# A change to a kernel

A Trainium2 kernel in raw Bass for eight cores. Each change is traced through the code before it is run; then its result is given, and at the end why.

## The inputs

From the reference program:

~~~python
kernel_name = 'mk_recurrent_d1_jaxref_r8_26de62'
~~~

The reference program's inputs, by name, type and shape, before any split over the cores:

~~~text
L0_attn_hidden_states: float32 [2, 1024, 512]
L0_attn_up_w: float32 [128, 512]
L0_attn_gate_w: float32 [128, 512]
L0_attn_local_point: float32 [128]
L0_attn_local_approx_output: float32 [512, 128]
L0_attn_fuse_weight: float32 [512, 128, 6]
L0_attn_discount_factor: float32 [6]
L0_attn_ffn_gate_w: float32 [1248, 512]
L0_attn_ffn_up_w: float32 [1248, 512]
L0_attn_ffn_down_w: float32 [512, 1248]
L0_ffn_gate_t: int32 [1792, 512]
L0_ffn_up_t: int32 [1792, 512]
L0_ffn_down_t: int32 [512, 1792]
L0_ffn_gate_s: float32 [1792]
L0_ffn_up_s: float32 [1792]
L0_ffn_down_s: float32 [512]
~~~

## The kernel

This version passes the check below.

~~~python
import math
from contextlib import ExitStack
import concourse.bass as bass
from concourse import mybir
P = 128
F32 = mybir.dt.float32
F32R = mybir.dt.float32r
F16 = mybir.dt.float16
I32 = mybir.dt.int32
ALU = mybir.AluOpType
ACT = mybir.ActivationFunctionType
CORES = 8
ALL_ROWS = 2048
ROWS = ALL_ROWS // CORES
RT = ROWS // P
H = 512
KT = H // P
S = 128
G = 6
FA, FB = 1792, 1248
JA = FA // P
JB = (FB + P - 1) // P
CW = KT * P
CHUNK = 3 * CW
GATE, UP, DOWN = PARTS = tuple(slice(i * CW, (i + 1) * CW) for i in range(3))
ORDER = "BBABABAABAABABAABAABAAAB"
UNITS = len(ORDER)
NTH = [ORDER[:u].count(ORDER[u]) for u in range(UNITS)]
UNIT_A = [u for u in range(UNITS) if ORDER[u] == "A"]
UNIT_B = [u for u in range(UNITS) if ORDER[u] == "B"]
assert len(UNIT_A) == JA and len(UNIT_B) == JB
RAW = 6
INTS = 4
WD = 4
WB = 4
HB = 3
WARM = 20
SPLIT = 2
TERM_AFTER = {u: n // 2 for n, u in enumerate(UNIT_A) if n % 2 == 0}
FUSE_AFTER = {u: n // 2 for n, u in enumerate(UNIT_A) if n % 2 == 1}
XS = 2.0 ** 11
HALF = H // 2
EPS = 1e-5
KEEP = 2.5
RESULTS = ((0, slice(0, H)), (1, slice(0, HALF)), (1, slice(HALF, H)))
GSC, USC, LP, DISC = 0, JA, 2 * JA, 2 * JA + 1
VEC = 2 * JA + 1 + G
def build(nc, x, wA, wB, wlocal, wfuse, vec, dscale, out):
    with ExitStack() as ctx:
        def sb(name, shape, dt):
            return ctx.enter_context(nc.sbuf_tensor(name, shape, dt))
        def psum(name):
            return ctx.enter_context(nc.psum_tensor(name, [P, 512], F32))
        def sem(name):
            return ctx.enter_context(nc.semaphore(name))
        xrow = sb("xrow", [P, RT, H], F32)
        xn = sb("xn", [P, RT, H], F32)
        res = xn
        xhi = sb("xhi", [P, KT, ROWS], F32R)
        xlo = sb("xlo", [P, KT, ROWS], F32R)
        xhi16 = sb("xhi16", [P, KT, ROWS], F16)
        xlo16 = sb("xlo16", [P, KT, ROWS], F16)
        bn = sb("bn", [P, RT, 6], F32)
        mv = sb("mv", [P, RT, 2], F32)
        negm = sb("negm", [P, 1], F32)
        rstd = sb("rstd", [P, RT], F32)
        eps = sb("eps", [P, 1], F32)
        unused = sb("unused", [P, 2], F32)
        ident = sb("ident", [P, P], F32)
        idle = sb("idle", [P, ROWS], F16)
        raw = sb("raw", [P, RAW, CHUNK], F32)
        wint = sb("wint", [P, INTS, 2 * CW], F16)
        wdown = sb("wdown", [P, WD, CW], F32R)
        whi = sb("whi", [P, WB, CHUNK], F32R)
        wlo = sb("wlo", [P, WB, CHUNK], F32R)
        lraw = sb("lraw", [P, 2 * CW], F32)
        lhi = sb("lhi", [P, 2 * CW], F32R)
        llo = sb("llo", [P, 2 * CW], F32R)
        fraw = sb("fraw", [P, G + 1, H], F32)
        fhi = sb("fhi", [P, G + 1, H], F32R)
        flo = sb("flo", [P, G + 1, H], F32R)
        vecs = sb("vecs", [P, VEC], F32)
        em = sb("em", [P, G], F32)
        euler = sb("euler", [P, G], F32)
        minus = sb("minus", [P, G], F32)
        dsb = sb("dsb", [P, H], F32)
        sg = sb("sg", [P, 2, ROWS], F32)
        h32 = sb("h32", [P, 2, ROWS], F32)
        hhi = sb("hhi", [P, HB, ROWS], F32R)
        hlo = sb("hlo", [P, HB, ROWS], F32R)
        up = sb("up", [P, 2, ROWS], F32)
        delta = sb("delta", [P, ROWS], F32)
        near = sb("near", [P, ROWS], F32)
        thi = sb("thi", [P, G + 1, ROWS], F32R)
        tlo = sb("tlo", [P, G + 1, ROWS], F32R)
        g = lraw[:, :].rearrange("p (i h) -> p i h", i=RT)
        late = sb("late", [P, HALF], F32)
        pair = [(psum(f"gate{i}"), psum(f"up{i}")) for i in range(2)]
        acc_a = [psum(f"acc_a{i}") for i in range(RT)]
        acc_b = [psum(f"acc_b{i}") for i in range(RT)]
        last_bank = pair[1][0]
        s_x = [sem(f"s_x{i}") for i in range(RT)]
        s_vec = sem("s_vec")
        s_ds = sem("s_ds")
        s_local = [sem(f"s_local{i}") for i in range(2)]
        s_fuse = [sem(f"s_fuse{m}") for m in range(G + 1)]
        s_part = [[sem(f"s_part{u}_{p}") for p in range(3)] for u in range(SPLIT)]
        s_raw = [sem(f"s_raw{i}") for i in range(RAW)]
        s_out = [sem(f"s_out{i}") for i in range(RT + 1)]
        s_eps = sem("s_eps")
        s_idle = sem("s_idle")
        s_xhi16 = sem("s_xhi16")
        s_xlo16 = sem("s_xlo16")
        s_scales = sem("s_scales")
        s_zero = sem("s_zero")
        s_id = sem("s_id")
        s_bn = sem("s_bn")
        s_ag = sem("s_ag")
        s_sd = sem("s_sd")
        s_neg = sem("s_neg")
        s_rs = sem("s_rs")
        s_xn = [sem(f"s_xn{i}") for i in range(RT)]
        s_T = sem("s_T")
        s_xhi = sem("s_xhi")
        s_xlo = sem("s_xlo")
        s_lhi = sem("s_lhi")
        s_llo = sem("s_llo")
        s_em = sem("s_em")
        s_pow = sem("s_pow")
        s_fhi = sem("s_fhi")
        s_flo = sem("s_flo")
        s_int = sem("s_int")
        s_wdown = sem("s_wdown")
        s_whi = sem("s_whi")
        s_wlo = sem("s_wlo")
        s_gate = sem("s_gate")
        s_up = sem("s_up")
        s_silu = sem("s_silu")
        s_free = sem("s_free")
        s_hhi = sem("s_hhi")
        s_hlo = sem("s_hlo")
        s_down = sem("s_down")
        s_dve = sem("s_dve")
        s_term = sem("s_term")
        s_ascaled = sem("s_ascaled")
        s_g = sem("s_g")
        s_s = sem("s_s")
        s_res = sem("s_res")
        block = ctx.enter_context(nc.Block())
        def banks(u):
            return pair[(u + 1) % 2]
        def landed(u, part):
            if u < SPLIT:
                return s_part[u][part], 16
            return s_raw[u % RAW], 16 * (u // RAW + (u % RAW >= SPLIT))
        def turned(i):
            return acc_b[i][:, :].rearrange("p (k r) -> p k r", k=KT)
        @block.sync
        def _(sp):
            def source(u):
                n = NTH[u]
                return (wA if ORDER[u] == "A" else wB)[:, n * CHUNK:(n + 1) * CHUNK]
            def target(u):
                to = raw[:, u % RAW, :]
                return to.bitcast(I32) if ORDER[u] == "A" else to
            for i in range(RT):
                sp.dma_start(xrow[:, i, :], x[i * P:(i + 1) * P, :]).then_inc(s_x[i], 16)
            for n in range(2):
                part = slice((1 - n) * CW, (2 - n) * CW)
                sp.dma_start(lraw[:, part], wlocal[:, part]).then_inc(s_local[n], 16)
            for u in range(SPLIT):
                for p, part in enumerate(PARTS):
                    sp.dma_start(target(u)[:, part], source(u)[:, part]).then_inc(s_part[u][p], 16)
            for u in range(SPLIT, UNITS):
                before = u - RAW
                if before >= 0:
                    if ORDER[before] == "A":
                        sp.wait_ge(s_int, NTH[before] + 1)
                        sp.wait_ge(s_wdown, NTH[before] + 1)
                    else:
                        sp.wait_ge(s_wlo, 3 * NTH[before] + 3)
                sp.dma_start(target(u), source(u)).then_inc(s_raw[u % RAW], 16)
                if u in FUSE_AFTER:
                    m = FUSE_AFTER[u]
                    sp.dma_start(fraw[:, m, :], wfuse[:, m * H:(m + 1) * H]).then_inc(s_fuse[m], 16)
            sp.dma_start(dsb[:, :], dscale).then_inc(s_ds, 16)
            for n, (i, cols) in enumerate(RESULTS):
                sp.wait_ge(s_res, n + 1)
                sp.dma_start(out[i * P:(i + 1) * P, cols], res[:, i, cols]).then_inc(s_out[n], 16)
            for n in range(len(RESULTS)):
                sp.wait_ge(s_out[n], 16)
        @block.gpsimd
        def _(pool):
            pool.memset(ident[:, :], 0.0).then_inc(s_zero, 1)
            pool.wait_ge(s_zero, 1)
            pool.affine_select(out=ident[:, :], in_=ident[:, :], compare_op=ALU.not_equal, fill=1.0, base=0,
                               pattern=[[-1, P]], channel_multiplier=1).then_inc(s_id, 1)
            pool.memset(euler[:, :], math.e).then_inc(s_pow, 1)
            pool.wait_ge(s_neg, 1)
            pool.wait_ge(s_rs, 1)
            pool.tensor_scalar(xn[:, 0, :], xrow[:, 0, :], negm[:, 0:1], rstd[:, 0:1], ALU.add, ALU.mult)\
                .then_inc(s_xn[0], 1)
            for n in range(2):
                part = slice((1 - n) * CW, (2 - n) * CW)
                pool.wait_ge(s_local[n], 16)
                pool.tensor_scalar(lhi[:, part], lraw[:, part], 1.0, 1.0, ALU.mult, ALU.mult).then_inc(s_lhi, 1)
            pool.wait_ge(s_vec, 16)
            pool.tensor_scalar(minus[:, :], vecs[:, DISC:DISC + G], -1.0, 1.0, ALU.mult, ALU.mult).then_inc(s_pow, 1)
            pool.wait_ge(s_pow, 2)
            pool.tensor_tensor(minus[:, 1:G], minus[:, 1:G], vecs[:, DISC:DISC + G - 1], ALU.add).then_inc(s_pow, 1)
            pool.wait_ge(s_pow, 3)
            pool.tensor_tensor(em[:, :], euler[:, :], minus[:, :], ALU.pow).then_inc(s_em, 1)
        @block.scalar
        def _(act):
            def integers_down(u):
                a = NTH[u]
                act.wait_ge(*landed(u, 2))
                if a >= WD:
                    act.wait_ge(s_down, UNIT_A[a - WD] + 1)
                act.activation(wdown[:, a % WD, :], raw[:, u % RAW, DOWN].bitcast(I32), ACT.Copy).then_inc(s_wdown, 1)
            def weights_high(u, p):
                b = NTH[u]
                act.wait_ge(*landed(u, p))
                if b >= WB and p == 0:
                    act.wait_ge(s_down, UNIT_B[b - WB] + 1)
                act.activation(whi[:, b % WB, PARTS[p]], raw[:, u % RAW, PARTS[p]], ACT.Copy).then_inc(s_whi, 1)
            def fuse_high(m):
                act.wait_ge(s_fuse[m], 16)
                act.activation(fhi[:, m, :], fraw[:, m, :], ACT.Copy).then_inc(s_fhi, 1)
            act.dma_start(vecs[:, :], vec).then_inc(s_vec, 16)
            act.wait_ge(s_eps, 1)
            act.activation(unused[:, 0:1], eps[:, :], ACT.Sqrt)
            for i in range(RT):
                act.wait_ge(s_ag, i + 1)
                act.activation(rstd[:, i:i + 1], mv[:, i, 1:2], ACT.Sqrt, bias=eps[:, 0:1]).then_inc(s_sd, 1)
                if i == 0:
                    act.activation(negm[:, :], mv[:, 0, 0:1], ACT.Copy, scale=-1.0).then_inc(s_neg, 1)
            for i in range(RT):
                act.wait_ge(s_T, i + 1)
                act.activation(xhi[:, :, i * P:(i + 1) * P], turned(i), ACT.Copy).then_inc(s_xhi, 1)
            act.activation(unused[:, 1:2], eps[:, :], ACT.Silu)
            weights_high(0, 0)
            weights_high(0, 1)
            for i in range(RT):
                act.wait_ge(s_xlo, i + 1)
                act.activation(xhi16[:, :, i * P:(i + 1) * P], turned(i), ACT.Copy, scale=XS).then_inc(s_xhi16, 1)
            weights_high(0, 2)
            for p in range(3):
                weights_high(1, p)
            act.wait_ge(s_scales, 2)
            for u in range(UNITS):
                coming = ORDER[u + 2] if u + 2 < UNITS else None
                act.wait_ge(s_gate, u + 2)
                act.activation(sg[:, u % 2, :], banks(u)[0][:, 0:ROWS], ACT.Silu,
                               scale=vecs[:, GSC + NTH[u]:GSC + NTH[u] + 1] if ORDER[u] == "A" else 1.0).then_inc(s_silu, 1)
                if coming == "B":
                    weights_high(u + 2, 0)
                act.wait_ge(s_free, u + 2)
                if u >= HB:
                    act.wait_ge(s_down, u - HB + 1)
                act.activation(hhi[:, u % HB, :], h32[:, u % 2, :], ACT.Copy).then_inc(s_hhi, 1)
                if coming == "A":
                    integers_down(u + 2)
                if coming == "B":
                    weights_high(u + 2, 1)
                    weights_high(u + 2, 2)
                if u in FUSE_AFTER:
                    fuse_high(FUSE_AFTER[u])
            for i in range(RT):
                act.wait_ge(s_ascaled, i + 1)
                act.activation(g[:, i, :], g[:, i, :], ACT.Silu).then_inc(s_g, 1)
        @block.vector
        def _(dve):
            steps = [0]
            def link(ins):
                steps[0] += 1
                ins.then_inc(s_dve, 1)
                dve.wait_ge(s_dve, steps[0])
            def stats(i):
                dve.wait_ge(s_x[i], 16)
                dve.bn_stats(bn[:, i, :], xrow[:, i, :]).then_inc(s_bn, 1)
            def aggregate(i):
                dve.wait_ge(s_bn, i + 1)
                dve.bn_aggr(mv[:, i, :], bn[:, i, :]).then_inc(s_ag, 1)
            def inverse(i):
                dve.wait_ge(s_sd, i + 1)
                dve.reciprocal(rstd[:, i:i + 1], rstd[:, i:i + 1]).then_inc(s_rs, 1)
            def local_low(n):
                part = slice((1 - n) * CW, (2 - n) * CW)
                dve.wait_ge(s_lhi, n + 1)
                dve.tensor_tensor(llo[:, part], lraw[:, part], lhi[:, part].bitcast(F32), ALU.subtract).then_inc(s_llo, 1)
            def weights_low(u, p):
                b, part = NTH[u], PARTS[p]
                if b >= WB and p == 0:
                    dve.wait_ge(s_down, UNIT_B[b - WB] + 1)
                dve.wait_ge(s_whi, 3 * b + p + 1)
                dve.tensor_tensor(wlo[:, b % WB, part], raw[:, u % RAW, part], whi[:, b % WB, part].bitcast(F32),
                                  ALU.subtract).then_inc(s_wlo, 1)
            def integers(u):
                a = NTH[u]
                dve.wait_ge(*landed(u, 1))
                if a >= INTS:
                    dve.wait_ge(s_up, UNIT_A[a - INTS] + 2)
                dve.tensor_scalar(wint[:, a % INTS, :], raw[:, u % RAW, 0:2 * CW].bitcast(I32), 1.0, None, ALU.mult)\
                    .then_inc(s_int, 1)
            def fuse_low(m):
                dve.wait_ge(s_fhi, m + 1)
                dve.tensor_tensor(flo[:, m, :], fraw[:, m, :], fhi[:, m, :].bitcast(F32), ALU.subtract).then_inc(s_flo, 1)
            def local_out():
                distance, projection = banks(-1)
                dve.wait_ge(s_gate, 1)
                dve.tensor_scalar(delta[:, :], distance[:, 0:ROWS], vecs[:, LP:LP + 1], None, ALU.subtract).then_inc(s_dve, 1)
                dve.wait_ge(s_up, 1)
                dve.tensor_scalar(up[:, 0, :], projection[:, 0:ROWS], 1.0, None, ALU.mult).then_inc(s_free, 1)
                steps[0] += 1
                dve.wait_ge(s_dve, steps[0])
                link(dve.scalar_tensor_tensor(out=near[:, :], in0=delta[:, :], scalar=KEEP, in1=delta[:, :],
                                              op0=ALU.is_le, op1=ALU.mult))
                link(dve.scalar_tensor_tensor(out=near[:, :], in0=delta[:, :], scalar=-KEEP, in1=near[:, :],
                                              op0=ALU.is_ge, op1=ALU.mult))
                dve.wait_ge(s_free, 1)
            def term(m):
                old, new = up[:, (m + 1) % 2, :], up[:, m % 2, :]
                if m:
                    if m == 1:
                        dve.wait_ge(s_em, 1)
                    link(dve.scalar_tensor_tensor(out=new, in0=old, scalar=em[:, m - 1:m], in1=(near if m == 5 else delta)[:, :],
                                                  op0=ALU.mult, op1=ALU.mult))
                link(dve.tensor_scalar(thi[:, m, :], new, 1.0, None, ALU.mult))
                dve.tensor_tensor(tlo[:, m, :], new, thi[:, m, :].bitcast(F32), ALU.subtract).then_inc(s_term, 1)
            dve.memset(idle[:, :], 0.0).then_inc(s_idle, 1)
            dve.memset(eps[:, :], EPS).then_inc(s_eps, 1)
            stats(0)
            aggregate(0)
            stats(1)
            inverse(0)
            aggregate(1)
            inverse(1)
            dve.wait_ge(s_rs, 2)
            dve.tensor_scalar(xn[:, 1, :], xrow[:, 1, :], mv[:, 1, 0:1], rstd[:, 1:2], ALU.subtract, ALU.mult)\
                .then_inc(s_xn[1], 1)
            for i in range(RT):
                rows = slice(i * P, (i + 1) * P)
                dve.wait_ge(s_xhi, i + 1)
                dve.tensor_tensor(xlo[:, :, rows], turned(i), xhi[:, :, rows].bitcast(F32), ALU.subtract).then_inc(s_xlo, 1)
            local_low(0)
            local_low(1)
            weights_low(0, 0)
            weights_low(0, 1)
            dve.wait_ge(s_vec, 16)
            for scales in (slice(GSC, GSC + JA), slice(USC, USC + JA)):
                dve.tensor_scalar(vecs[:, scales], vecs[:, scales], 1.0 / XS, None, ALU.mult).then_inc(s_scales, 1)
            local_out()
            for i in range(RT):
                rows = slice(i * P, (i + 1) * P)
                dve.wait_ge(s_xhi16, i + 1)
                dve.scalar_tensor_tensor(out=xlo16[:, :, rows], in0=turned(i), scalar=XS, in1=xhi16[:, :, rows],
                                         op0=ALU.mult, op1=ALU.subtract).then_inc(s_xlo16, 1)
            weights_low(0, 2)
            for p in range(3):
                weights_low(1, p)
            dve.wait_ge(s_scales, 2)
            for u in range(UNITS):
                coming = ORDER[u + 2] if u + 2 < UNITS else None
                dve.wait_ge(s_up, u + 2)
                dve.wait_ge(s_silu, u + 1)
                dve.scalar_tensor_tensor(out=h32[:, u % 2, :], in0=banks(u)[1][:, 0:ROWS],
                                         scalar=vecs[:, USC + NTH[u]:USC + NTH[u] + 1] if ORDER[u] == "A" else 1.0,
                                         in1=sg[:, u % 2, :], op0=ALU.mult, op1=ALU.mult).then_inc(s_free, 1)
                if coming == "A":
                    integers(u + 2)
                if coming == "B":
                    weights_low(u + 2, 0)
                dve.wait_ge(s_hhi, u + 1)
                dve.tensor_tensor(hlo[:, u % HB, :], h32[:, u % 2, :], hhi[:, u % HB, :].bitcast(F32), ALU.subtract)\
                    .then_inc(s_hlo, 1)
                if coming == "B":
                    weights_low(u + 2, 1)
                    weights_low(u + 2, 2)
                if u in TERM_AFTER:
                    term(TERM_AFTER[u])
                if u in FUSE_AFTER:
                    fuse_low(FUSE_AFTER[u])
            dve.wait_ge(s_ds, 16)
            dve.wait_ge(s_down, UNIT_A[-1] + 1)
            for i in range(RT):
                dve.tensor_tensor(g[:, i, :], acc_a[i][:, :], dsb[:, :], ALU.mult).then_inc(s_ascaled, 1)
            def scaled(dst, part, i, cols):
                link(dve.tensor_tensor(dst, part, g[:, i, cols], ALU.mult))
            dve.wait_ge(s_g, RT)
            for n, (i, cols) in enumerate(RESULTS):
                if n < 2:
                    dve.wait_ge(s_s, n + 1)
                scaled(res[:, i, cols], acc_b[i][:, cols], i, cols)
                whole = dve.tensor_tensor(res[:, i, cols], res[:, i, cols], xrow[:, i, cols], ALU.add)
                if n < 2:
                    whole.then_inc(s_res, 1)
                else:
                    link(whole)
                    dve.wait_ge(s_s, n + 1)
                    scaled(late[:, :], last_bank[:, 0:HALF], i, cols)
                    dve.tensor_tensor(res[:, i, cols], res[:, i, cols], late[:, :], ALU.add).then_inc(s_res, 1)
        @block.tensor
        def _(pe):
            def keep_warm(n):
                for _ in range(n):
                    pe.matmul(pair[1][0][:, 0:ROWS], idle[:, 0:P], idle[:, :], start=True, stop=True)
            def times(bank, w, rows, first=False, final=False):
                for k in range(KT):
                    ins = pe.matmul(bank[:, 0:ROWS], w[:, k * P:(k + 1) * P], rows[:, k, :],
                                    start=(first and k == 0), stop=(final and k == KT - 1))
                return ins
            def local():
                distance, projection = banks(-1)
                far, near_by = slice(CW, 2 * CW), slice(0, CW)
                pe.wait_ge(s_xhi, RT)
                pe.wait_ge(s_lhi, 1)
                times(distance, lhi[:, far], xhi, first=True)
                pe.wait_ge(s_lhi, 2)
                times(projection, lhi[:, near_by], xhi, first=True)
                pe.wait_ge(s_llo, 1)
                times(distance, llo[:, far], xhi)
                pe.wait_ge(s_xlo, RT)
                times(distance, lhi[:, far], xlo, final=True).then_inc(s_gate, 1)
                times(projection, lhi[:, near_by], xlo)
                pe.wait_ge(s_llo, 2)
                times(projection, llo[:, near_by], xhi, final=True).then_inc(s_up, 1)
            def gate_up(u):
                n = NTH[u]
                if u >= 1:
                    pe.wait_ge(s_free, u)
                gate, up_bank = banks(u)
                if ORDER[u] == "A":
                    w = wint[:, n % INTS, :]
                    pe.wait_ge(s_int, n + 1)
                    if n == 0:
                        pe.wait_ge(s_xlo16, RT)
                    times(gate, w[:, GATE], xhi16, first=True)
                    times(gate, w[:, GATE], xlo16, final=True).then_inc(s_gate, 1)
                    times(up_bank, w[:, UP], xhi16, first=True)
                    times(up_bank, w[:, UP], xlo16, final=True).then_inc(s_up, 1)
                else:
                    hi, lo = whi[:, n % WB, :], wlo[:, n % WB, :]
                    pe.wait_ge(s_wlo, 3 * n + 1)
                    times(gate, hi[:, GATE], xhi, first=True)
                    times(gate, hi[:, GATE], xlo)
                    times(gate, lo[:, GATE], xhi, final=True).then_inc(s_gate, 1)
                    pe.wait_ge(s_wlo, 3 * n + 2)
                    times(up_bank, hi[:, UP], xhi, first=True)
                    times(up_bank, hi[:, UP], xlo)
                    times(up_bank, lo[:, UP], xhi, final=True).then_inc(s_up, 1)
            def down_passes(u):
                n = NTH[u]
                if ORDER[u] == "A":
                    wd = wdown[:, n % WD, :]
                    return [(hhi, wd), (hlo, wd)]
                wd = whi[:, n % WB, DOWN]
                return [(hhi, wd), (hlo, wd), (hhi, wlo[:, n % WB, DOWN])]
            def down(u):
                n = NTH[u]
                pe.wait_ge(s_hlo, u + 1)
                if ORDER[u] == "A":
                    pe.wait_ge(s_wdown, n + 1)
                    acc, last = acc_a, n == JA - 1
                else:
                    pe.wait_ge(s_wlo, 3 * n + 3)
                    if n == 0:
                        pe.wait_ge(s_xlo16, RT)
                    acc, last = acc_b, False
                passes = down_passes(u)
                for i in range(RT):
                    for p, (h, w) in enumerate(passes):
                        ins = pe.matmul(acc[i][:, :], h[:, u % HB, i * P:(i + 1) * P], w,
                                        start=(n == 0 and p == 0), stop=(last and p == len(passes) - 1))
                ins.then_inc(s_down, 1)
            def taylor_and_last_down(bank, i, cols, start):
                rows, u = slice(i * P, (i + 1) * P), UNITS - 1
                for m in range(G + 1):
                    for p, (a, w) in enumerate(((thi, fhi), (tlo, fhi), (thi, flo))):
                        pe.matmul(bank, a[:, m, rows], w[:, m, cols], start=(start and m == 0 and p == 0), stop=False)
                pe.wait_ge(s_hlo, UNITS)
                passes = down_passes(u)
                for p, (h, w) in enumerate(passes):
                    ins = pe.matmul(bank, h[:, u % HB, rows], w[:, cols], start=False, stop=(p == len(passes) - 1))
                ins.then_inc(s_s, 1)
            pe.wait_ge(s_idle, 1)
            keep_warm(WARM)
            pe.wait_ge(s_id, 1)
            for i in range(RT):
                pe.wait_ge(s_xn[i], 1)
                for k in range(KT):
                    ins = pe.transpose(acc_b[i][:, k * P:(k + 1) * P], xn[:, i, k * P:(k + 1) * P], ident[:, :])
                ins.then_inc(s_T, 1)
            local()
            for u in range(UNITS):
                gate_up(u)
                if u >= 2:
                    down(u - 2)
            down(UNITS - 2)
            pe.wait_ge(s_wlo, 3 * JB)
            pe.wait_ge(s_term, G + 1)
            pe.wait_ge(s_flo, G + 1)
            for n, (i, cols) in enumerate(RESULTS):
                if n == 2:
                    pe.wait_ge(s_free, UNITS)
                taylor_and_last_down(last_bank[:, 0:HALF] if n == 2 else acc_b[i][:, cols], i, cols, n == 2)
def kernel(**inputs):
    import numpy as np
    import concourse.bacc as bacc
    from concourse.bass_utils import run_bass_kernel_spmd as run
    def pad_tiles(w, tiles):
        return np.concatenate([w, np.zeros((tiles * P - w.shape[0], w.shape[1]), w.dtype)])
    def first(w, tiles):
        return pad_tiles(w, tiles).reshape(tiles, P, KT, P).transpose(3, 0, 2, 1).reshape(P, tiles, CW)
    def second(w, tiles):
        return pad_tiles(w.T, tiles).reshape(tiles, P, H).transpose(1, 0, 2)
    def chunks(gate, up, down, tiles):
        return np.stack([first(gate, tiles), first(up, tiles), second(down, tiles)], axis=2).reshape(P, tiles * CHUNK)
    a = {k: np.asarray(v) for k, v in inputs.items()}
    shared = {
        "wA": chunks(a["L0_ffn_gate_t"], a["L0_ffn_up_t"], a["L0_ffn_down_t"], JA),
        "wB": chunks(a["L0_attn_ffn_gate_w"], a["L0_attn_ffn_up_w"], a["L0_attn_ffn_down_w"], JB),
        "wlocal": np.concatenate([first(a["L0_attn_up_w"], 1)[:, 0], first(a["L0_attn_gate_w"], 1)[:, 0]], axis=1),
        "wfuse": np.concatenate([a["L0_attn_local_approx_output"].T[:, None], a["L0_attn_fuse_weight"].transpose(1, 2, 0)],
                                axis=1).reshape(P, (G + 1) * H),
        "vec": np.concatenate([a["L0_ffn_gate_s"].reshape(JA, P).T, a["L0_ffn_up_s"].reshape(JA, P).T,
                               a["L0_attn_local_point"].reshape(P, 1),
                               np.broadcast_to(a["L0_attn_discount_factor"], (P, G))], axis=1),
        "dscale": np.broadcast_to(a["L0_ffn_down_s"], (P, H)),
    }
    shared = {k: np.ascontiguousarray(v) for k, v in shared.items()}
    rows = a["L0_attn_hidden_states"].reshape(CORES, ROWS, H)
    maps = [{"x": np.ascontiguousarray(rows[c]), **shared} for c in range(CORES)]
    nc = bacc.Bacc("TRN2", target_bir_lowering=False, num_devices=CORES)
    order = ("x", "wA", "wB", "wlocal", "wfuse", "vec", "dscale")
    args = [nc.dram_tensor(f"in_{k}", maps[0][k].shape, mybir.dt.from_np(maps[0][k].dtype), kind="ExternalInput").ap()
            for k in order]
    out = nc.dram_tensor("out", (ROWS, H), F32, kind="ExternalOutput").ap()
    build(nc, *args, out)
    r = run(nc, [{f"in_{k}": v for k, v in m.items()} for m in maps], core_ids=list(range(CORES)))
    return np.concatenate([r.results[c]["out"] for c in range(CORES)]).reshape(2, ALL_ROWS // 2, H)
~~~

## The check

Each version is built for the chip and then run in the instruction-level simulator with its race detector on. The run must end, and the outputs must be finite and agree with the reference within bounds. A version can fail by a data race, a semaphore race, a deadlock, NaN or inf, wrong values, a read of memory that it has not written, or a refusal by the build. The simulator fills memory that was never written with NaN and refuses most reads of bytes that still belong to an earlier tile.

## Change 1, to the kernel above

~~~diff
--- before.py
+++ after.py
@@ -23,7 +23,7 @@
 CW = KT * P
 CHUNK = 3 * CW
 GATE, UP, DOWN = PARTS = tuple(slice(i * CW, (i + 1) * CW) for i in range(3))
-ORDER = "BBABABAABAABABAABAABAAAB"
+ORDER = "BBBABAABAABAABABAABAAAAB"
 UNITS = len(ORDER)
 NTH = [ORDER[:u].count(ORDER[u]) for u in range(UNITS)]
 UNIT_A = [u for u in range(UNITS) if ORDER[u] == "A"]
@@ -34,10 +34,12 @@
 WD = 4
 WB = 4
 HB = 3
-WARM = 20
-SPLIT = 2
+WARM = 24
+FILL = 2
+SPLIT = 3
 TERM_AFTER = {u: n // 2 for n, u in enumerate(UNIT_A) if n % 2 == 0}
 FUSE_AFTER = {u: n // 2 for n, u in enumerate(UNIT_A) if n % 2 == 1}
+LOCAL_PARTS = (slice(CW, CW + CW // 2), slice(CW + CW // 2, 2 * CW), slice(0, CW))
 XS = 2.0 ** 11
 HALF = H // 2
 EPS = 1e-5
@@ -63,6 +65,8 @@
         bn = sb("bn", [P, RT, 6], F32)
         mv = sb("mv", [P, RT, 2], F32)
         negm = sb("negm", [P, 1], F32)
+        ones = sb("ones", [P, 1], F32)
+        inv = sb("inv", [P, 1], F32)
         rstd = sb("rstd", [P, RT], F32)
         eps = sb("eps", [P, 1], F32)
         unused = sb("unused", [P, 2], F32)
@@ -96,13 +100,14 @@
         g = lraw[:, :].rearrange("p (i h) -> p i h", i=RT)
         late = sb("late", [P, HALF], F32)
         pair = [(psum(f"gate{i}"), psum(f"up{i}")) for i in range(2)]
-        acc_a = [psum(f"acc_a{i}") for i in range(RT)]
-        acc_b = [psum(f"acc_b{i}") for i in range(RT)]
+        turned = ctx.enter_context(nc.psum_tensor("turned", [P, KT, 512], F32))
+        acc_a = [turned[:, i, :] for i in range(RT)]
+        acc_b = [turned[:, RT + i, :] for i in range(RT)]
         last_bank = pair[1][0]
         s_x = [sem(f"s_x{i}") for i in range(RT)]
         s_vec = sem("s_vec")
         s_ds = sem("s_ds")
-        s_local = [sem(f"s_local{i}") for i in range(2)]
+        s_local = [sem(f"s_local{i}") for i in range(3)]
         s_fuse = [sem(f"s_fuse{m}") for m in range(G + 1)]
         s_part = [[sem(f"s_part{u}_{p}") for p in range(3)] for u in range(SPLIT)]
         s_raw = [sem(f"s_raw{i}") for i in range(RAW)]
@@ -119,9 +124,12 @@
         s_sd = sem("s_sd")
         s_neg = sem("s_neg")
         s_rs = sem("s_rs")
+        s_ones = sem("s_ones")
+        s_inv = sem("s_inv")
         s_xn = [sem(f"s_xn{i}") for i in range(RT)]
         s_T = sem("s_T")
-        s_xhi = sem("s_xhi")
+        s_xhi_act = sem("s_xhi_act")
+        s_xhi_dve = sem("s_xhi_dve")
         s_xlo = sem("s_xlo")
         s_lhi = sem("s_lhi")
         s_llo = sem("s_llo")
@@ -131,8 +139,8 @@
         s_flo = sem("s_flo")
         s_int = sem("s_int")
         s_wdown = sem("s_wdown")
-        s_whi = sem("s_whi")
-        s_wlo = sem("s_wlo")
+        s_whi = [sem(f"s_whi{p}") for p in range(3)]
+        s_wlo = [sem(f"s_wlo{p}") for p in range(3)]
         s_gate = sem("s_gate")
         s_up = sem("s_up")
         s_silu = sem("s_silu")
@@ -153,8 +161,8 @@
             if u < SPLIT:
                 return s_part[u][part], 16
             return s_raw[u % RAW], 16 * (u // RAW + (u % RAW >= SPLIT))
-        def turned(i):
-            return acc_b[i][:, :].rearrange("p (k r) -> p k r", k=KT)
+        def both(n):
+            return slice(2 * n, 2 * n + 2)
         @block.sync
         def _(sp):
             def source(u):
@@ -165,12 +173,12 @@
                 return to.bitcast(I32) if ORDER[u] == "A" else to
             for i in range(RT):
                 sp.dma_start(xrow[:, i, :], x[i * P:(i + 1) * P, :]).then_inc(s_x[i], 16)
-            for n in range(2):
-                part = slice((1 - n) * CW, (2 - n) * CW)
+            for n, part in enumerate(LOCAL_PARTS):
                 sp.dma_start(lraw[:, part], wlocal[:, part]).then_inc(s_local[n], 16)
-            for u in range(SPLIT):
-                for p, part in enumerate(PARTS):
-                    sp.dma_start(target(u)[:, part], source(u)[:, part]).then_inc(s_part[u][p], 16)
+            for u, p in ((0, 0), (0, 1), (1, 0), (1, 1), (0, 2), (2, 0), (2, 1), (1, 2), (2, 2)):
+                sp.dma_start(target(u)[:, PARTS[p]], source(u)[:, PARTS[p]]).then_inc(s_part[u][p], 16)
+                if u == 0 and p == 1:
+                    sp.dma_start(vecs[:, :], vec).then_inc(s_vec, 16)
             for u in range(SPLIT, UNITS):
                 before = u - RAW
                 if before >= 0:
@@ -178,7 +186,8 @@
                         sp.wait_ge(s_int, NTH[before] + 1)
                         sp.wait_ge(s_wdown, NTH[before] + 1)
                     else:
-                        sp.wait_ge(s_wlo, 3 * NTH[before] + 3)
+                        for p in range(3):
+                            sp.wait_ge(s_wlo[p], NTH[before] + 1)
                 sp.dma_start(target(u), source(u)).then_inc(s_raw[u % RAW], 16)
                 if u in FUSE_AFTER:
                     m = FUSE_AFTER[u]
@@ -196,12 +205,15 @@
             pool.affine_select(out=ident[:, :], in_=ident[:, :], compare_op=ALU.not_equal, fill=1.0, base=0,
                                pattern=[[-1, P]], channel_multiplier=1).then_inc(s_id, 1)
             pool.memset(euler[:, :], math.e).then_inc(s_pow, 1)
+            pool.memset(ones[:, :], 1.0).then_inc(s_ones, 1)
+            pool.wait_ge(s_ones, 1)
+            pool.wait_ge(s_sd, 1)
+            pool.tensor_tensor(inv[:, :], ones[:, :], rstd[:, 0:1], ALU.divide).then_inc(s_inv, 1)
             pool.wait_ge(s_neg, 1)
-            pool.wait_ge(s_rs, 1)
-            pool.tensor_scalar(xn[:, 0, :], xrow[:, 0, :], negm[:, 0:1], rstd[:, 0:1], ALU.add, ALU.mult)\
+            pool.wait_ge(s_inv, 1)
+            pool.tensor_scalar(xn[:, 0, :], xrow[:, 0, :], negm[:, 0:1], inv[:, 0:1], ALU.add, ALU.mult)\
                 .then_inc(s_xn[0], 1)
-            for n in range(2):
-                part = slice((1 - n) * CW, (2 - n) * CW)
+            for n, part in enumerate(LOCAL_PARTS):
                 pool.wait_ge(s_local[n], 16)
                 pool.tensor_scalar(lhi[:, part], lraw[:, part], 1.0, 1.0, ALU.mult, ALU.mult).then_inc(s_lhi, 1)
             pool.wait_ge(s_vec, 16)
@@ -223,11 +235,10 @@
                 act.wait_ge(*landed(u, p))
                 if b >= WB and p == 0:
                     act.wait_ge(s_down, UNIT_B[b - WB] + 1)
-                act.activation(whi[:, b % WB, PARTS[p]], raw[:, u % RAW, PARTS[p]], ACT.Copy).then_inc(s_whi, 1)
+                act.activation(whi[:, b % WB, PARTS[p]], raw[:, u % RAW, PARTS[p]], ACT.Copy).then_inc(s_whi[p], 1)
             def fuse_high(m):
                 act.wait_ge(s_fuse[m], 16)
                 act.activation(fhi[:, m, :], fraw[:, m, :], ACT.Copy).then_inc(s_fhi, 1)
-            act.dma_start(vecs[:, :], vec).then_inc(s_vec, 16)
             act.wait_ge(s_eps, 1)
             act.activation(unused[:, 0:1], eps[:, :], ACT.Sqrt)
             for i in range(RT):
@@ -235,21 +246,21 @@
                 act.activation(rstd[:, i:i + 1], mv[:, i, 1:2], ACT.Sqrt, bias=eps[:, 0:1]).then_inc(s_sd, 1)
                 if i == 0:
                     act.activation(negm[:, :], mv[:, 0, 0:1], ACT.Copy, scale=-1.0).then_inc(s_neg, 1)
-            for i in range(RT):
-                act.wait_ge(s_T, i + 1)
-                act.activation(xhi[:, :, i * P:(i + 1) * P], turned(i), ACT.Copy).then_inc(s_xhi, 1)
+            for k in (0, 2):
+                act.wait_ge(s_T, k + 1)
+                act.activation(xhi[:, k, :], turned[:, k, 0:ROWS], ACT.Copy).then_inc(s_xhi_act, 1)
             act.activation(unused[:, 1:2], eps[:, :], ACT.Silu)
             weights_high(0, 0)
             weights_high(0, 1)
-            for i in range(RT):
-                act.wait_ge(s_xlo, i + 1)
-                act.activation(xhi16[:, :, i * P:(i + 1) * P], turned(i), ACT.Copy, scale=XS).then_inc(s_xhi16, 1)
-            weights_high(0, 2)
-            for p in range(3):
-                weights_high(1, p)
-            act.wait_ge(s_scales, 2)
+            for n in range(2):
+                act.wait_ge(s_xlo, n + 1)
+                act.activation(xhi16[:, both(n), :], turned[:, both(n), 0:ROWS], ACT.Copy, scale=XS).then_inc(s_xhi16, 1)
+            weights_high(1, 0)
+            weights_high(1, 1)
             for u in range(UNITS):
                 coming = ORDER[u + 2] if u + 2 < UNITS else None
+                if u == UNIT_A[0]:
+                    act.wait_ge(s_scales, 2)
                 act.wait_ge(s_gate, u + 2)
                 act.activation(sg[:, u % 2, :], banks(u)[0][:, 0:ROWS], ACT.Silu,
                                scale=vecs[:, GSC + NTH[u]:GSC + NTH[u] + 1] if ORDER[u] == "A" else 1.0).then_inc(s_silu, 1)
@@ -264,6 +275,9 @@
                 if coming == "B":
                     weights_high(u + 2, 1)
                     weights_high(u + 2, 2)
+                if u == 0:
+                    weights_high(0, 2)
+                    weights_high(1, 2)
                 if u in FUSE_AFTER:
                     fuse_high(FUSE_AFTER[u])
             for i in range(RT):
@@ -285,17 +299,16 @@
             def inverse(i):
                 dve.wait_ge(s_sd, i + 1)
                 dve.reciprocal(rstd[:, i:i + 1], rstd[:, i:i + 1]).then_inc(s_rs, 1)
-            def local_low(n):
-                part = slice((1 - n) * CW, (2 - n) * CW)
-                dve.wait_ge(s_lhi, n + 1)
+            def local_low(part, halves):
+                dve.wait_ge(s_lhi, halves)
                 dve.tensor_tensor(llo[:, part], lraw[:, part], lhi[:, part].bitcast(F32), ALU.subtract).then_inc(s_llo, 1)
             def weights_low(u, p):
                 b, part = NTH[u], PARTS[p]
                 if b >= WB and p == 0:
                     dve.wait_ge(s_down, UNIT_B[b - WB] + 1)
-                dve.wait_ge(s_whi, 3 * b + p + 1)
+                dve.wait_ge(s_whi[p], b + 1)
                 dve.tensor_tensor(wlo[:, b % WB, part], raw[:, u % RAW, part], whi[:, b % WB, part].bitcast(F32),
-                                  ALU.subtract).then_inc(s_wlo, 1)
+                                  ALU.subtract).then_inc(s_wlo[p], 1)
             def integers(u):
                 a = NTH[u]
                 dve.wait_ge(*landed(u, 1))
@@ -308,17 +321,19 @@
                 dve.tensor_tensor(flo[:, m, :], fraw[:, m, :], fhi[:, m, :].bitcast(F32), ALU.subtract).then_inc(s_flo, 1)
             def local_out():
                 distance, projection = banks(-1)
+                dve.wait_ge(s_vec, 16)
                 dve.wait_ge(s_gate, 1)
                 dve.tensor_scalar(delta[:, :], distance[:, 0:ROWS], vecs[:, LP:LP + 1], None, ALU.subtract).then_inc(s_dve, 1)
                 dve.wait_ge(s_up, 1)
                 dve.tensor_scalar(up[:, 0, :], projection[:, 0:ROWS], 1.0, None, ALU.mult).then_inc(s_free, 1)
                 steps[0] += 1
                 dve.wait_ge(s_dve, steps[0])
+                dve.wait_ge(s_free, 1)
+            def nearby():
                 link(dve.scalar_tensor_tensor(out=near[:, :], in0=delta[:, :], scalar=KEEP, in1=delta[:, :],
                                               op0=ALU.is_le, op1=ALU.mult))
                 link(dve.scalar_tensor_tensor(out=near[:, :], in0=delta[:, :], scalar=-KEEP, in1=near[:, :],
                                               op0=ALU.is_ge, op1=ALU.mult))
-                dve.wait_ge(s_free, 1)
             def term(m):
                 old, new = up[:, (m + 1) % 2, :], up[:, m % 2, :]
                 if m:
@@ -333,32 +348,32 @@
             stats(0)
             aggregate(0)
             stats(1)
-            inverse(0)
             aggregate(1)
-            inverse(1)
-            dve.wait_ge(s_rs, 2)
-            dve.tensor_scalar(xn[:, 1, :], xrow[:, 1, :], mv[:, 1, 0:1], rstd[:, 1:2], ALU.subtract, ALU.mult)\
-                .then_inc(s_xn[1], 1)
-            for i in range(RT):
-                rows = slice(i * P, (i + 1) * P)
-                dve.wait_ge(s_xhi, i + 1)
-                dve.tensor_tensor(xlo[:, :, rows], turned(i), xhi[:, :, rows].bitcast(F32), ALU.subtract).then_inc(s_xlo, 1)
-            local_low(0)
-            local_low(1)
+            dve.wait_ge(s_sd, 2)
+            dve.reciprocal(rstd[:, 1:2], rstd[:, 1:2]).then_inc(s_rs, 1)
+            dve.wait_ge(s_rs, 1)
+            for n in range(2):
+                cols = slice(n * HALF, (n + 1) * HALF)
+                dve.tensor_scalar(xn[:, 1, cols], xrow[:, 1, cols], mv[:, 1, 0:1], rstd[:, 1:2], ALU.subtract, ALU.mult)\
+                    .then_inc(s_xn[1], 1)
+            for k in (1, 3):
+                dve.wait_ge(s_T, k + 1)
+                dve.tensor_scalar(xhi[:, k, :], turned[:, k, 0:ROWS], 1.0, None, ALU.mult).then_inc(s_xhi_dve, 1)
+            for n in range(2):
+                dve.wait_ge(s_xhi_act, n + 1)
+                dve.wait_ge(s_xhi_dve, n + 1)
+                dve.tensor_tensor(xlo[:, both(n), :], turned[:, both(n), 0:ROWS], xhi[:, both(n), :].bitcast(F32), ALU.subtract)\
+                    .then_inc(s_xlo, 1)
+            local_low(slice(CW, 2 * CW), 2)
+            local_low(slice(0, CW), 3)
             weights_low(0, 0)
             weights_low(0, 1)
+            local_out()
+            weights_low(1, 0)
+            weights_low(1, 1)
             dve.wait_ge(s_vec, 16)
             for scales in (slice(GSC, GSC + JA), slice(USC, USC + JA)):
                 dve.tensor_scalar(vecs[:, scales], vecs[:, scales], 1.0 / XS, None, ALU.mult).then_inc(s_scales, 1)
-            local_out()
-            for i in range(RT):
-                rows = slice(i * P, (i + 1) * P)
-                dve.wait_ge(s_xhi16, i + 1)
-                dve.scalar_tensor_tensor(out=xlo16[:, :, rows], in0=turned(i), scalar=XS, in1=xhi16[:, :, rows],
-                                         op0=ALU.mult, op1=ALU.subtract).then_inc(s_xlo16, 1)
-            weights_low(0, 2)
-            for p in range(3):
-                weights_low(1, p)
             dve.wait_ge(s_scales, 2)
             for u in range(UNITS):
                 coming = ORDER[u + 2] if u + 2 < UNITS else None
@@ -377,6 +392,16 @@
                 if coming == "B":
                     weights_low(u + 2, 1)
                     weights_low(u + 2, 2)
+                if u == 0:
+                    weights_low(0, 2)
+                    for n in range(2):
+                        dve.wait_ge(s_xhi16, n + 1)
+                        dve.scalar_tensor_tensor(out=xlo16[:, both(n), :], in0=turned[:, both(n), 0:ROWS], scalar=XS,
+                                                 in1=xhi16[:, both(n), :], op0=ALU.mult, op1=ALU.subtract).then_inc(s_xlo16, 1)
+                if u == 1:
+                    weights_low(1, 2)
+                if u == 2:
+                    nearby()
                 if u in TERM_AFTER:
                     term(TERM_AFTER[u])
                 if u in FUSE_AFTER:
@@ -410,42 +435,57 @@
                     ins = pe.matmul(bank[:, 0:ROWS], w[:, k * P:(k + 1) * P], rows[:, k, :],
                                     start=(first and k == 0), stop=(final and k == KT - 1))
                 return ins
-            def local():
+            def some(bank, w, rows, k, first=False, final=False):
+                return pe.matmul(bank[:, 0:ROWS], w[:, k * P:(k + 1) * P], rows[:, k, :], start=first, stop=final)
+            def local_and_first():
                 distance, projection = banks(-1)
+                gate, up_bank = banks(0)
                 far, near_by = slice(CW, 2 * CW), slice(0, CW)
-                pe.wait_ge(s_xhi, RT)
-                pe.wait_ge(s_lhi, 1)
-                times(distance, lhi[:, far], xhi, first=True)
-                pe.wait_ge(s_lhi, 2)
+                for k in range(KT):
+                    pe.wait_ge(s_lhi, k // 2 + 1)
+                    pe.wait_ge(s_xhi_dve if k % 2 else s_xhi_act, k // 2 + 1)
+                    some(distance, lhi[:, far], xhi, k, first=(k == 0))
+                keep_warm(FILL)
+                pe.wait_ge(s_lhi, 3)
                 times(projection, lhi[:, near_by], xhi, first=True)
+                for k in range(KT):
+                    pe.wait_ge(s_xlo, k // 2 + 1)
+                    some(distance, lhi[:, far], xlo, k)
+                times(projection, lhi[:, near_by], xlo)
                 pe.wait_ge(s_llo, 1)
-                times(distance, llo[:, far], xhi)
-                pe.wait_ge(s_xlo, RT)
-                times(distance, lhi[:, far], xlo, final=True).then_inc(s_gate, 1)
-                times(projection, lhi[:, near_by], xlo)
+                times(distance, llo[:, far], xhi, final=True).then_inc(s_gate, 1)
+                pe.wait_ge(s_whi[0], 1)
+                times(gate, whi[:, 0, GATE], xhi, first=True)
                 pe.wait_ge(s_llo, 2)
                 times(projection, llo[:, near_by], xhi, final=True).then_inc(s_up, 1)
+                pe.wait_ge(s_whi[1], 1)
+                times(up_bank, whi[:, 0, UP], xhi, first=True)
+                times(gate, whi[:, 0, GATE], xlo)
+                pe.wait_ge(s_wlo[0], 1)
+                times(gate, wlo[:, 0, GATE], xhi, final=True).then_inc(s_gate, 1)
+                times(up_bank, whi[:, 0, UP], xlo)
+                pe.wait_ge(s_wlo[1], 1)
+                times(up_bank, wlo[:, 0, UP], xhi, final=True).then_inc(s_up, 1)
             def gate_up(u):
                 n = NTH[u]
-                if u >= 1:
-                    pe.wait_ge(s_free, u)
+                pe.wait_ge(s_free, u)
                 gate, up_bank = banks(u)
                 if ORDER[u] == "A":
                     w = wint[:, n % INTS, :]
                     pe.wait_ge(s_int, n + 1)
                     if n == 0:
-                        pe.wait_ge(s_xlo16, RT)
+                        pe.wait_ge(s_xlo16, 2)
                     times(gate, w[:, GATE], xhi16, first=True)
                     times(gate, w[:, GATE], xlo16, final=True).then_inc(s_gate, 1)
                     times(up_bank, w[:, UP], xhi16, first=True)
                     times(up_bank, w[:, UP], xlo16, final=True).then_inc(s_up, 1)
                 else:
                     hi, lo = whi[:, n % WB, :], wlo[:, n % WB, :]
-                    pe.wait_ge(s_wlo, 3 * n + 1)
+                    pe.wait_ge(s_wlo[0], n + 1)
                     times(gate, hi[:, GATE], xhi, first=True)
                     times(gate, hi[:, GATE], xlo)
                     times(gate, lo[:, GATE], xhi, final=True).then_inc(s_gate, 1)
-                    pe.wait_ge(s_wlo, 3 * n + 2)
+                    pe.wait_ge(s_wlo[1], n + 1)
                     times(up_bank, hi[:, UP], xhi, first=True)
                     times(up_bank, hi[:, UP], xlo)
                     times(up_bank, lo[:, UP], xhi, final=True).then_inc(s_up, 1)
@@ -463,9 +503,9 @@
                     pe.wait_ge(s_wdown, n + 1)
                     acc, last = acc_a, n == JA - 1
                 else:
-                    pe.wait_ge(s_wlo, 3 * n + 3)
+                    pe.wait_ge(s_wlo[2], n + 1)
                     if n == 0:
-                        pe.wait_ge(s_xlo16, RT)
+                        pe.wait_ge(s_xlo16, 2)
                     acc, last = acc_b, False
                 passes = down_passes(u)
                 for i in range(RT):
@@ -486,18 +526,20 @@
             pe.wait_ge(s_idle, 1)
             keep_warm(WARM)
             pe.wait_ge(s_id, 1)
-            for i in range(RT):
-                pe.wait_ge(s_xn[i], 1)
-                for k in range(KT):
-                    ins = pe.transpose(acc_b[i][:, k * P:(k + 1) * P], xn[:, i, k * P:(k + 1) * P], ident[:, :])
-                ins.then_inc(s_T, 1)
-            local()
-            for u in range(UNITS):
+            pe.wait_ge(s_xn[0], 1)
+            for k in range(KT):
+                pe.transpose(turned[:, k, 0:P], xn[:, 0, k * P:(k + 1) * P], ident[:, :])
+            for k in range(KT):
+                pe.wait_ge(s_xn[1], k // 2 + 1)
+                pe.transpose(turned[:, k, P:2 * P], xn[:, 1, k * P:(k + 1) * P], ident[:, :]).then_inc(s_T, 1)
+            keep_warm(FILL)
+            local_and_first()
+            for u in range(1, UNITS):
                 gate_up(u)
                 if u >= 2:
                     down(u - 2)
             down(UNITS - 2)
-            pe.wait_ge(s_wlo, 3 * JB)
+            pe.wait_ge(s_wlo[2], JB)
             pe.wait_ge(s_term, G + 1)
             pe.wait_ge(s_flo, G + 1)
             for n, (i, cols) in enumerate(RESULTS):
~~~

### Trace

1. Hunks in diff order.
- `ORDER` changes; `WARM` 24, `FILL` 2, `SPLIT` 3; `LOCAL_PARTS` added.
- SBUF `ones`, `inv` added. PSUM `turned` [P,4,512] replaces four bank tensors; `acc_a`, `acc_b` become slices of it.
- Semaphores: three `s_local`, `s_ones`, `s_inv`, `s_xhi_act`, `s_xhi_dve`; `s_whi` and `s_wlo` become three each. `both(n)` added.
- SP: local parts in three, split parts of units 0 to 2 reordered, `vecs` load moved here, reuse waits per part.
- Pool: `inv` by divide, feeds `xn` row 0.
- ACT: `xhi` by k, `xhi16` by k pairs, `s_scales` wait moved, DOWN parts of units 0 and 1 moved into trip u=0.
- DVE: `xn` row 1 in halves, `xhi` k=1,3, `xlo` by pairs, `local_out` earlier, `nearby` at u=2, `weights_low(0, 2)` and `xlo16` at u=0, `weights_low(1, 2)` at u=1.
- PE: transposes by k, `local_and_first`, unit loop from 1, per-part waits.

2. The order string. B sits at 0,1,2,4,7,10,13,15,18,23, which is 10; A at the other 14. `JA` = 14 and `JB` = 10, so the assert holds. Units 0, 1 and 2 are all B, with NTH 0, 1, 2.

3. PSUM. `turned` is 4 x 2 KiB, and `pair` holds four banks, so all eight are used. `turned[:, k, 0:ROWS]` lies in bank k. ACT reads banks 0 and 2 after `s_T` 1 and 3; DVE reads 1 and 3 after `s_T` 2 and 4. PE's last transpose into bank k carries increment k+1. Can ACT and DVE meet in one bank? DVE's `xlo` n=0 reads banks 0,1 after `s_xhi_act` 1 while ACT may be in bank 2. ACT's `xhi16` n=0 follows `s_xlo` 1 while DVE is in banks 2,3. DVE's `xlo16` pair n follows `s_xhi16` n+1. No pair overlaps.

4. Pool and statistics. `inv` is written after `s_sd` 1 and `s_ones` 1, and read after `s_inv` 1. DVE no longer inverts `rstd[:, 0:1]`, so its sole writer is ACT. `s_rs` reaches 1 only from `rstd[:, 1:2]`, and DVE waits for 1. These writes precede their reads.

5. `local_and_first`. k=0,1 need `s_lhi` 1 (CW to CW+256), and k=2,3 need 2; that matches `LOCAL_PARTS`. The near part waits for 3. `llo` far waits for 2 high halves, near for 3. `keep_warm(FILL)` writes `pair[1][0]`, which unit 0's gate opens with `first=True` only later. `distance` and `projection` are in `pair[0]`. Unit 1 reuses `pair[0]` after `s_free` 1, issued after both reads on DVE. This section closes.

6. Is there a deadlock at DVE's `local_out`? It needs `s_up` 1, for which PE needs `s_whi[0]` 1 and `s_llo` 2. `weights_high(0, 0)` waits only on its load, and both `local_low` calls precede `local_out`. It does not hang.

7. ACT trip u=0: `coming` is ORDER[2] = "B". It issues `weights_high(2, 0)`, then `hhi`, `weights_high(2, 1)`, `weights_high(2, 2)`, and only then `weights_high(0, 2)` and `weights_high(1, 2)`. So `s_whi[2]` counts unit 2, unit 0, unit 1. Can DVE read too early? Its first wait on this semaphore is in `weights_low(2, 2)`: `dve.wait_ge(s_whi[p], b + 1)` with b=2, which is 3. All three high parts are complete by then, so the later waits for 1 and 2 are harmless.

8. The same question for `s_wlo[2]`. DVE trip u=0 issues, under `coming == "B"`, `weights_low(u + 2, 1)` and `weights_low(u + 2, 2)`, and afterwards, under `if u == 0:`, `weights_low(0, 2)`. Trip u=1 ends with `weights_low(1, 2)`. The value is thus 1 after unit 2, 2 after unit 0, 3 after unit 1. Consumers assume that value n+1 covers B unit n.

9. SP consumer. For u=6, before=0 and ORDER[0] is "B": `for p in range(3): sp.wait_ge(s_wlo[p], NTH[before] + 1)` waits for 1, 1, 1. `s_wlo[2]` reaches 1 when unit 2's low part finishes. The load then writes all of `raw[:, 0, :]`. `weights_low(0, 2)`, next on DVE, reads `raw[:, 0, DOWN]`. Does anything else hold SP back? Units 3, 4 and 5 have no waits and no other wait precedes u=6. Nothing orders this read before the DMA write.

10. For u=7, before=1, the wait on `s_wlo[2]` is for 2, met by unit 0. `weights_low(1, 2)` reads `raw[:, 1, DOWN]` only in trip u=1, after `s_up` 3, `s_silu` 2 and `s_hhi` 2. The load of unit 7 (index 7 % 6 = 1) is unordered with it, and the gap is wider: the bytes may really be replaced first, so that values would suffer too.

11. PE consumer. `down(0)` waits for `s_wlo[2]` 1, met by unit 2, but also for `s_xlo16` 2, whose increments follow `weights_low(0, 2)` in DVE's strict FIFO. That read is covered. `down(1)` runs after `gate_up(3)`. Its waits are `s_hlo` 2 and `s_wlo[2]` 2; `gate_up(3)` adds `s_free` 3, `s_int` 1 and `s_xlo16` 2. In trip u=1, `integers(3)` and `hlo` are both issued before `weights_low(1, 2)`. Every wait can be met while `wlo[:, 1, DOWN]` is unwritten, and `down_passes(1)` reads it. The 16 matmuls of `gate_up(3)` probably give enough time, but they are no order.

12. Remaining places. `down(2)` waits for 3, which covers all three. Later B units are issued in order, so counts agree again. `vecs` is loaded on SP and awaited before `local_out`; `s_scales` 2 is awaited by ACT at u=3, its first A unit. `near` is written at u=2, before `term(5)`.

13. Weighing. The first fault met is the load of unit 6 into raw slot 0 against DVE's read of unit 0's DOWN part; the load of unit 7 against slot 1 and PE's `down(1)` read follow. All increments of `s_wlo[2]` come from one queue in a fixed order, so the semaphore itself is well defined and the loss is ordering on memory. Wrong values are possible from step 10, but the race detector should report unordered accesses first. The forecast is a data race.

Verdict before the run: it fails with a data race (chance of passing: 4 in 100).

### Result

The version was refused by the build.

~~~text
AssertionError: tensor_tensor on nc.gpsimd: divide with in0 dt.float32, in1 dt.float32 and out dt.float32 has no Pool-engine datapath: with a floating-point out the Pool engine runs only pow, or add, subtract and mult on floating-point inputs (neuron-cc: NCC_IBIR766 "the Pool engine only supports pow/add/subtract/mult for float TensorTensor", or NCC_IXCG966 / NCC_IXCG083 when in0 is a 32- or 64-bit integer); use nc.vector.tensor_tensor
  line 581, in kernel: build(nc, *args, out)
  line 201, in build: @block.gpsimd
  line 211, in _: pool.tensor_tensor(inv[:, :], ones[:, :], rstd[:, 0:1], ALU.divide).then_inc(s_inv, 1)
~~~

## Trying a fix

The build refuses `tensor_tensor on nc.gpsimd`: `divide` with float32 `in0`, `in1` and `out` has no Pool datapath. The line that change 1 added, `pool.tensor_tensor(inv[:, :], ones[:, :], rstd[:, 0:1], ALU.divide)`, sets it off; it is the only divide on Pool. A repair must supply the reciprocal by `pow`, `add`, `subtract` or `mult`. `rstd` raised to -1 is that value, and Pool already runs `pow` for `em`, so row 0 stays off DVE.

Steps 8 to 11 name a second fault that this refusal hides: `s_wlo[2]` counts units 2, 0, 1, while SP and PE take n+1 for B unit n. Both DOWN sequences must run 0, 1, 2. Reordering DVE alone would let unit 2's `s_whi[2]` increment meet unit 0's wait, so ACT is reordered too.

~~~diff
--- before.py
+++ after.py
@@ -206,8 +206,8 @@
                                pattern=[[-1, P]], channel_multiplier=1).then_inc(s_id, 1)
             pool.memset(euler[:, :], math.e).then_inc(s_pow, 1)
-            pool.memset(ones[:, :], 1.0).then_inc(s_ones, 1)
+            pool.memset(ones[:, :], -1.0).then_inc(s_ones, 1)
             pool.wait_ge(s_ones, 1)
             pool.wait_ge(s_sd, 1)
-            pool.tensor_tensor(inv[:, :], ones[:, :], rstd[:, 0:1], ALU.divide).then_inc(s_inv, 1)
+            pool.tensor_tensor(inv[:, :], rstd[:, 0:1], ones[:, :], ALU.pow).then_inc(s_inv, 1)
             pool.wait_ge(s_neg, 1)
             pool.wait_ge(s_inv, 1)
@@ -273,10 +273,10 @@
                 if coming == "A":
                     integers_down(u + 2)
+                if u == 0:
+                    weights_high(0, 2)
+                    weights_high(1, 2)
                 if coming == "B":
                     weights_high(u + 2, 1)
                     weights_high(u + 2, 2)
-                if u == 0:
-                    weights_high(0, 2)
-                    weights_high(1, 2)
                 if u in FUSE_AFTER:
                     fuse_high(FUSE_AFTER[u])
@@ -390,15 +390,15 @@
                 dve.tensor_tensor(hlo[:, u % HB, :], h32[:, u % 2, :], hhi[:, u % HB, :].bitcast(F32), ALU.subtract)\
                     .then_inc(s_hlo, 1)
+                if u == 0:
+                    weights_low(0, 2)
+                    weights_low(1, 2)
                 if coming == "B":
                     weights_low(u + 2, 1)
                     weights_low(u + 2, 2)
                 if u == 0:
-                    weights_low(0, 2)
                     for n in range(2):
                         dve.wait_ge(s_xhi16, n + 1)
                         dve.scalar_tensor_tensor(out=xlo16[:, both(n), :], in0=turned[:, both(n), 0:ROWS], scalar=XS,
                                                  in1=xhi16[:, both(n), :], op0=ALU.mult, op1=ALU.subtract).then_inc(s_xlo16, 1)
-                if u == 1:
-                    weights_low(1, 2)
                 if u == 2:
                     nearby()
~~~

`pow` on float32 is a form the message allows, and -1 gives the reciprocal within rounding. With the DOWN parts issued 0, 1, 2 on ACT and DVE, `s_whi[2]` at n+1 covers unit n for DVE, and `s_wlo[2]` at n+1 covers it for SP and PE. The moved calls wait only on loads issued unconditionally and on ACT, so no cycle appears. Left over is the risk of another build rule, such as a read across two banks of `turned`, or an unseen race. Chance of passing: 83 in 100.

The patched version passed the check.

The run confirms that the build accepts `ALU.pow` and that the patched version passes; it was not run on a chip. The patch cures the refusal. No run tested the DOWN reorder alone. "row 0 stays off DVE" is false: `stats(0)` and `aggregate(0)` run there; its reciprocal and normalization are kept off DVE. The reorder issues unit 2's UP parts after the DOWN parts of units 0 and 1. "A repair must supply the reciprocal by `pow`, `add`, `subtract` or `mult`" is too strong: that holds only if it stays on Pool, and the reciprocal could also go on DVE.

## Why change 1 failed

The deciding rule comes from the message: it limits a Pool `tensor_tensor` with a floating-point output to a short list of operations, whatever order the semaphores give. Before the change, Pool computed no reciprocal: `inverse(0)` ran `dve.reciprocal`, and Pool waited for `s_rs` 1 before it read `rstd[:, 0:1]`. The kernel's other Pool `tensor_tensor` calls use operations on the list.

On a chip. The build refuses this version, so no program exists and nothing reaches a chip.

The trace in hindsight. Step 4 missed the fault, although what it says of the order holds. Of `inv` it checked only when it is written and read, and it closed with "These writes precede their reads". That `ALU.divide` is an operation Pool can run on float32 was assumed without a check. The call and the declarations of its operands, together with the Pool rule, decide the case. Step 13 then ranked a race first, although a build refusal comes before any run.

In step 2 the counts of 10 and 14 hold.

Steps 8 to 11 hold by the code, but the failing version was refused before its schedule could run, so no run shows that race. The patched version issues the DOWN parts of units 0, 1 and 2 in that order and passes, which agrees with those steps without proving them.

To carry over. When a change adds a Pool `tensor_tensor` with a floating-point output, check its ALU operation against pow, add, subtract and mult (the last three on floating-point inputs) before tracing its ordering, since the build refuses divide there.
